# A change to a kernel

A Trainium2 kernel in Tile. Each change is traced through the code before it is run; then its result is given, and at the end why.

## The reference

~~~python
import numpy as np
import jax
import jax.numpy as jnp
def _softmax(x, axis=-1):
    return jax.nn.softmax(x, axis=axis)
def _gelu(x):
    return jax.nn.gelu(x, approximate=True)
def _silu(x):
    return jax.nn.silu(x)
def _sigmoid(x):
    return jax.nn.sigmoid(x)
def _layernorm(x, axis=-1, eps=1e-05):
    m = jnp.mean(x, axis=axis, keepdims=True)
    v = jnp.var(x, axis=axis, keepdims=True)
    return (x - m) / jnp.sqrt(v + eps)
def _scatter_add(tgt, idx, src, axis=0):
    return tgt.at[idx].add(src)
def _segment_sum(src, seg, n):
    return jax.ops.segment_sum(src, seg, n)
kernel_name = 'mk_macaron_d1_jaxref_r4_2dcbd9'
def setup_inputs(seed: int=0):
    np.random.seed(seed)
    _w = jnp.asarray
    def _L0_attn_setup():
        import jax, jax.numpy as jnp
        import numpy as np
        B, S, E, H, KVH = (2, 256, 512, 16, 4)
        D = E // H
        RATIO = H // KVH
        NEG = -1e+30
        EPS = 1e-08
        LAM_INIT = 0.8 - 0.6 * float(np.exp(-0.3 * 0))
        def _rope(t):
            d2 = t.shape[-1]
            theta = 1.0 / 10000.0 ** (jnp.arange(0, d2, 2, dtype=jnp.float32) / d2)
            ang = jnp.arange(t.shape[1], dtype=jnp.float32)[:, None] * theta[None, :]
            cos = jnp.cos(ang)[None, :, None, :]
            sin = jnp.sin(ang)[None, :, None, :]
            tr = t.reshape(*t.shape[:-1], d2 // 2, 2)
            re, im = (tr[..., 0], tr[..., 1])
            out = jnp.stack([re * cos - im * sin, re * sin + im * cos], axis=-1)
            return out.reshape(t.shape)
        key = jax.random.key(seed)
        ks = jax.random.split(key, 10)
        sc = 0.02
        return {'x': jax.random.normal(ks[0], (B, S, E), jnp.float32), 'Wq': jax.random.normal(ks[1], (E, 2 * H * D), jnp.float32) * sc, 'Wk': jax.random.normal(ks[2], (E, 2 * KVH * D), jnp.float32) * sc, 'Wv': jax.random.normal(ks[3], (E, KVH * D), jnp.float32) * sc, 'Wo': jax.random.normal(ks[4], (E, E), jnp.float32) * sc, 'lq1': jax.random.normal(ks[5], (H, D), jnp.float32) * 0.1, 'lq2': jax.random.normal(ks[6], (H, D), jnp.float32) * 0.1, 'lk1': jax.random.normal(ks[7], (H, D), jnp.float32) * 0.1, 'lk2': jax.random.normal(ks[8], (H, D), jnp.float32) * 0.1, 'rms_w': jnp.ones((D,), jnp.float32)}
    _L0_attn_in = _L0_attn_setup()
    def _L0_ffn_setup():
        import jax, jax.numpy as jnp
        import numpy as np
        NUM_EXPERTS = 16
        C = 1.0
        key = jax.random.key(seed)
        k1, k2, k3 = jax.random.split(key, 3)
        b, s, h = (4, 512, 512)
        return {'x': jax.random.normal(k1, (b, s, h), dtype=jnp.float32), 'router_w': jax.random.normal(k2, (h, NUM_EXPERTS), dtype=jnp.float32) * 0.02, 'router_b': jnp.zeros((NUM_EXPERTS,), dtype=jnp.float32), 'expert_w': jax.random.normal(k3, (h, h), dtype=jnp.float32) * 0.02, 'expert_b': jnp.zeros((h,), dtype=jnp.float32)}
    _L0_ffn_in = _L0_ffn_setup()
    _d = {'L0_attn_x': _L0_attn_in['x'], 'L0_attn_Wq': _L0_attn_in['Wq'], 'L0_attn_Wk': _L0_attn_in['Wk'], 'L0_attn_Wv': _L0_attn_in['Wv'], 'L0_attn_Wo': _L0_attn_in['Wo'], 'L0_attn_lq1': _L0_attn_in['lq1'], 'L0_attn_lq2': _L0_attn_in['lq2'], 'L0_attn_lk1': _L0_attn_in['lk1'], 'L0_attn_lk2': _L0_attn_in['lk2'], 'L0_attn_rms_w': _L0_attn_in['rms_w'], 'L0_ffn_router_w': _L0_ffn_in['router_w'], 'L0_ffn_router_b': _L0_ffn_in['router_b'], 'L0_ffn_expert_w': _L0_ffn_in['expert_w'], 'L0_ffn_expert_b': _L0_ffn_in['expert_b']}
    _x0 = _d['L0_attn_x']
    _d['L0_attn_x'] = jax.random.normal(jax.random.fold_in(jax.random.key(seed), 1), (8, 512, 512), dtype=_x0.dtype)
    del _x0
    return _d
def reference(L0_attn_x, L0_attn_Wq, L0_attn_Wk, L0_attn_Wv, L0_attn_Wo, L0_attn_lq1, L0_attn_lq2, L0_attn_lk1, L0_attn_lk2, L0_attn_rms_w, L0_ffn_router_w, L0_ffn_router_b, L0_ffn_expert_w, L0_ffn_expert_b):
    def _L0_attn_ref(x, Wq, Wk, Wv, Wo, lq1, lq2, lk1, lk2, rms_w):
        import jax, jax.numpy as jnp
        import numpy as np
        B, S, E, H, KVH = (2, 256, 512, 16, 4)
        D = E // H
        RATIO = H // KVH
        NEG = -1e+30
        EPS = 1e-08
        LAM_INIT = 0.8 - 0.6 * float(np.exp(-0.3 * 0))
        def _rope(t):
            d2 = t.shape[-1]
            theta = 1.0 / 10000.0 ** (jnp.arange(0, d2, 2, dtype=jnp.float32) / d2)
            ang = jnp.arange(t.shape[1], dtype=jnp.float32)[:, None] * theta[None, :]
            cos = jnp.cos(ang)[None, :, None, :]
            sin = jnp.sin(ang)[None, :, None, :]
            tr = t.reshape(*t.shape[:-1], d2 // 2, 2)
            re, im = (tr[..., 0], tr[..., 1])
            out = jnp.stack([re * cos - im * sin, re * sin + im * cos], axis=-1)
            return out.reshape(t.shape)
        b, s, _ = x.shape
        q = (x @ Wq).reshape(b, s, H, 2 * D)
        k = (x @ Wk).reshape(b, s, KVH, 2 * D)
        v = (x @ Wv).reshape(b, s, KVH, D)
        q = _rope(q)
        k = _rope(k)
        k = jnp.repeat(k, RATIO, axis=2)
        v = jnp.repeat(v, RATIO, axis=2)
        qd = q.reshape(b, s, H, 2, D)
        kd = k.reshape(b, s, H, 2, D)
        energy = jnp.einsum('bqhad,bkhad->bahqk', qd, kd)
        causal = jnp.triu(jnp.ones((s, s), dtype=bool), 1)
        energy = jnp.where(causal, NEG, energy)
        scores = jax.nn.softmax(energy / np.sqrt(D), axis=-1)
        lam = (jnp.exp(jnp.sum(lq1 * lk1, -1)) - jnp.exp(jnp.sum(lq2 * lk2, -1)) + LAM_INIT)[None, :, None, None]
        diff = scores[:, 0] - lam * scores[:, 1]
        diff = jnp.where(causal, NEG, diff)
        diff = jax.nn.softmax(diff, axis=-1)
        att = jnp.einsum('bhqv,bvhd->bqhd', diff, v)
        att = att * jax.lax.rsqrt(jnp.mean(att * att, axis=-1, keepdims=True) + EPS) * rms_w
        att = att * (1.0 - LAM_INIT)
        return att.reshape(b, s, E) @ Wo
    def _L0_ffn_ref(x, router_w, router_b, expert_w, expert_b):
        import jax, jax.numpy as jnp
        import numpy as np
        NUM_EXPERTS = 16
        C = 1.0
        b, s, h = x.shape
        bs = b * s
        k = min(int(bs * C / NUM_EXPERTS), bs)
        xf = x.reshape(bs, h)
        logits = xf @ router_w + router_b
        S = jax.nn.softmax(logits, axis=-1)
        G, idx = jax.lax.top_k(S.T, k)
        tokens = xf[idx]
        out = jnp.einsum('ekh,hd->ekd', tokens, expert_w) + expert_b
        weighted = G[..., None] * out
        y = jnp.zeros((bs, h), dtype=x.dtype).at[idx.reshape(-1)].add(weighted.reshape(-1, h))
        return y.reshape(b, s, h)
    x = L0_attn_x
    x = x + 0.5 * _L0_ffn_ref(_layernorm(x, axis=-1), L0_ffn_router_w, L0_ffn_router_b, L0_ffn_expert_w, L0_ffn_expert_b)
    x = x + _L0_attn_ref(_layernorm(x, axis=-1), L0_attn_Wq, L0_attn_Wk, L0_attn_Wv, L0_attn_Wo, L0_attn_lq1, L0_attn_lq2, L0_attn_lk1, L0_attn_lk2, L0_attn_rms_w)
    x = x + 0.5 * _L0_ffn_ref(_layernorm(x, axis=-1), L0_ffn_router_w, L0_ffn_router_b, L0_ffn_expert_w, L0_ffn_expert_b)
    return x
_drawn_inputs = setup_inputs
def setup_inputs(seed=0):
    import zlib
    import numpy as np
    out = dict(_drawn_inputs(seed))
    spreads = {'L0_attn_rms_w': (1.0, 0.2), 'L0_ffn_router_b': (0.0, 0.8), 'L0_ffn_expert_b': (0.0, 0.1)}
    factors = {'L0_attn_Wq': 8.0,
     'L0_attn_Wk': 8.0,
     'L0_attn_lq1': 8.0,
     'L0_attn_lq2': 8.0,
     'L0_attn_lk1': 8.0,
     'L0_attn_lk2': 8.0}
    for name, (base, spread) in spreads.items():
        noise = np.random.default_rng([zlib.crc32(name.encode()), seed]).standard_normal(out[name].shape)
        drawn = base * np.exp(spread * noise) if base else spread * noise
        out[name] = jnp.asarray(drawn.astype(out[name].dtype))
    for name, factor in factors.items():
        out[name] = (out[name] * factor).astype(out[name].dtype)
    return out
~~~

## The kernel

This version passes the check below. Parts that the changes do not touch are left out, as marked.

~~~python
from contextlib import ExitStack
from types import SimpleNamespace
import concourse.bass as bass
import concourse.tile as tile
from concourse import mybir
from concourse._compat import with_exitstack
from concourse.masks import make_identity
F32 = mybir.dt.float32
I32 = mybir.dt.int32
AF = mybir.ActivationFunctionType
ALU = mybir.AluOpType
AX = mybir.AxisListType
PSUM = bass.MemoryType.PSUM
P = 128
B, S, E = 8, 512, 512
NT = B * S // P
TPB = S // P
EC = E // P
# ... lines 19 to 21 left out
NEXP = 16
TOPK = B * S // NEXP
# ... lines 24 to 27 left out
C_COSQ, C_SINQ, C_COSK, C_SINK = 0, S, 2 * S, 3 * S
C_SWAP = 4 * S
# ... lines 30 to 32 left out
C_ALL = C_SEG + B
@with_exitstack
def macaron_kernel(
# ... lines 36 to 42 left out
    lq1: bass.AP,
    lq2: bass.AP,
    lk1: bass.AP,
    lk2: bass.AP,
# ... lines 47 to 53 left out
):
    nc = tc.nc
    xt = x.rearrange("b (i p) e -> b p i e", p=P)
    outt = out.rearrange("b (i p) e -> b p i e", p=P)
    keep = ctx.enter_context(tc.tile_pool(name="keep", bufs=1))
    x_sb = [keep.tile([P, TPB, E], F32, name=f"x{b}", tag=f"x{b}") for b in range(B)]
    rb_sb = keep.tile([P, NEXP], F32, name="rb_sb")
    nc.gpsimd.dma_start(rb_sb, router_b.partition_broadcast(P))
    cst = keep.tile([P, 2 * S], F32, name="cst")
    cosk, sink = cst[:, :S], cst[:, S:]
    ident = keep.tile([P, P], F32, name="ident")
    make_identity(nc, ident)
    mpos = keep.tile([P, S], F32, name="mpos")
    nc.gpsimd.memset(mpos, 0.0)
    nc.gpsimd.affine_select(
        out=mpos, in_=mpos, compare_op=ALU.is_ge, fill=BIG, base=2 * (S - Q), pattern=[[-2, S]],
        channel_multiplier=1,
    )
    hsum = keep.tile([P, 32], F32, name="hsum")
    nc.gpsimd.memset(hsum, 1.0 / D)
    for base, mult in ((0, 1), (D - 1, -1)):
        nc.gpsimd.affine_select(
            out=hsum, in_=hsum, compare_op=ALU.is_ge, fill=0.0, base=base,
            pattern=[[-D * mult, 32]], channel_multiplier=mult,
        )
    idle = keep.tile([P, 1], F32, name="idle")
    nc.vector.tensor_reduce(
        idle, ident.rearrange("p (c k) -> p c k", c=4)[:, :, 4:], AX.XY, ALU.add
    )
    parity = keep.tile([P, 2], F32, name="parity")
    of_head = ident.rearrange("p (q h) -> p h q", h=2)
    nc.vector.tensor_reduce(parity, of_head, AX.X, ALU.add)
    root_eps = keep.tile([P, 2], F32, name="root_eps")
    nc.vector.tensor_scalar(root_eps, parity, RMS_EPS**0.5, None, ALU.mult)
    both = keep.tile([P, Q], F32, name="both")
    nc.vector.tensor_tensor(both, of_head[:, 0], of_head[:, 1], ALU.add)
    ln_eps = keep.tile([P, 1], F32, name="ln_eps")
    nc.gpsimd.memset(ln_eps, LN_EPS)
    sum4 = keep.tile([P, NEXP], F32, name="sum4")
    def pool(name, side):
        stack = ExitStack()
        p = stack.enter_context(tc.tile_pool(name=name, bufs=1, side=side, reuse_waits="tile"))
        return SimpleNamespace(tile=p.tile, close=stack.close)
    banks = ctx.enter_context(tc.tile_pool(name="ps", bufs=1, space=PSUM))
    turns = {}
    def bank(of, name, shape=(P, S)):
        n = turns[of] = turns.get(of, -1) + 1
# ... lines 101 to 112 stand in the diff
    wq_sb = wpool.tile([P, EC, 2 * H * D], F32, name="wq_sb")
    wk_sb = wpool.tile([P, EC, 2 * KVH * D], F32, name="wk_sb")
    wv_sb = wpool.tile([P, EC, KVH * D], F32, name="wv_sb")
    wo_sb = keep.tile([P, 2, 2, E], F32, name="wo_sb")
    rms_sb = keep.tile([P, 1], F32, name="rms_sb")
    over = keep.tile([P, 2, 4, 2], F32, name="over")
    nc.gpsimd.memset(over, -1.0)
    neglam = over.rearrange("p g (q a) r -> p (g q) a r", a=2)[:, :, 1, :]
    def load_weights():
        nc.sync.dma_start(cst, consts[:, C_COSK:C_SWAP])
        nc.sync.dma_start(wk_sb, wk.rearrange("(c p) n -> p c n", p=P))
# ... lines 124 to 135 left out
    lsum = [keep.tile([P, H], F32, name=f"lsum{n}", tag=f"lsum{n}") for n in range(2)]
    lqk = {}
    def lambda_load(n, a, c):
        def do(pool):
            lqk[n] = [pool.tile([P, H, D], F32, name=f"l{m}t{n}", tag=f"l{m}t") for m in "qk"]
            nc.sync.dma_start(lqk[n][0], a.partition_broadcast(P))
            nc.sync.dma_start(lqk[n][1], c.partition_broadcast(P))
        return do
    def lambda_products(n):
        return lambda pool: nc.gpsimd.tensor_mul(lqk[n][0], lqk[n][0], lqk[n][1])
    def lambda_sums(n):
        return lambda pool: nc.vector.tensor_reduce(lsum[n], lqk[n][0], AX.X, ALU.add)
    def lambda_exp(n):
        return lambda pool: nc.scalar.activation(lsum[n], lsum[n], AF.Exp)
    def lambda_end(wp):
        nc.gpsimd.tensor_sub(lsum[1], lsum[1], lsum[0])
        nc.gpsimd.tensor_scalar(lsum[1], lsum[1], -LAM_INIT, None, ALU.add)
        for h in range(2):
            nc.gpsimd.tensor_scalar(
                lsum[0].rearrange("p (g h r) -> p g h r", g=KVH, h=2)[:, :, h],
                lsum[1].rearrange("p (g h r) -> p g h r", g=KVH, h=2)[:, :, h],
                parity[:, h : h + 1], None, ALU.mult,
            )
        two = lsum[0].rearrange("p (g h r) -> p g h r", g=KVH, h=2)
        nc.gpsimd.tensor_tensor(neglam, two[:, :, 0], two[:, :, 1], ALU.add)
    def scale_wo_rows(wp):
        nc.gpsimd.tensor_scalar(rms_sb, rms_sb, 1.0 - LAM_INIT, None, ALU.mult)
    def scale_wo(q):
        def do(wp):
            nc.gpsimd.tensor_scalar(
                wo_sb[:, q // 2, q % 2], wo_sb[:, q // 2, q % 2], rms_sb, None, ALU.mult
# ... lines 167 to 191 stand in the diff
            held["eb"] = new("we", "eb", [P, E], tag="eb")
            nc.sync.dma_start(held["eb"], expert_b.partition_broadcast(P))
        def load_choice():
            held["sel"] = new("sel", "sel", [P, C_ALL - C_BLK])
            nc.sync.dma_start(held["sel"], consts[:, C_BLK:])
        def stats_tile(b, i):
            if i == 0:
                mvs[b] = tiny.tile([P, TPB, 2], F32, name=f"mv{f}_{b}", tag="mv")
# ... lines 200 to 214 stand in the diff
            stats_root(b)
            stats_shift(b)
        def normalise(b, tiles=range(TPB), engine=nc.gpsimd):
            first = None
            for i in tiles:
                xns[b, i] = new("xn", f"xn{b}_{i}_", [P, E], bufs=4)
                ins = engine.tensor_scalar(
                    xns[b, i], x_sb[b][:, i, :], rstds[b][:, i : i + 1], nmrs[b][:, i : i + 1],
                    ALU.mult, ALU.add,
                )
                first = first or ins
            return first
        def turn_pe(b, i):
            tps[b, i] = bank(at["tp"], f"tp{f}_{b}_{i}")
            xn = xns.pop((b, i))
            for c in range(EC):
                nc.tensor.transpose(
                    tps[b, i][:, c * P : (c + 1) * P], xn[:, c * P : (c + 1) * P], ident
                )
        def turn_put(b, i):
            if b not in buf:
                buf[b] = new(f"y{b}", f"y{b}_", [P, TPB, E])
            nc.scalar.copy(buf[b][:, i, :], tps.pop((b, i)))
        def turn(b, tiles):
# ... lines 239 to 255 stand in the diff
                nc.tensor.matmul(
                    lgs[b][:, i, :], lgT[b][:, i * P : (i + 1) * P], sum4, start=True, stop=True
                )
        def sums_put(b):
            if "l" not in held:
                held["l"] = new("l", "l", [P, B, TPB, NEXP])
            nc.vector.tensor_tensor(
                held["l"][:, b], lgs.pop(b), rb_sb.unsqueeze(1).to_broadcast([P, TPB, NEXP]),
                ALU.add,
            )
        products = [(b, i, c) for b in range(B) for i in range(TPB) for c in range(EC)]
        def product():
            b, i, c = products.pop(0)
            if c == 0:
                held["yps"] = bank(at["y"], f"yps{f}_{b}_{i}")
            nc.tensor.matmul(
                held["yps"], buf[b][:, i, c * P : (c + 1) * P], held["we"][:, c, :],
                start=(c == 0), stop=(c == EC - 1),
            )
            return (b, i, held["yps"]) if c == EC - 1 else None
        def product_put(b, i, yps):
# ... lines 277 to 297 stand in the diff
            nc.vector.tensor_reduce(m2, l3, AX.X, ALU.add)
# ... lines 299 to 316 stand in the diff
                    expert(1)
            def third():
                logits_pe(b)
                logits_put(b)
# ... lines 321 to 342 stand in the diff
            nc.vector.memset(thr, 0)
            gt = new("xn", "gt", [P, S], bufs=4)
            for bit in range(29, -1, -1):
                cand = tiny.tile([P, 1], I32, name=f"cand{f}_{bit}", tag="cand")
                nc.vector.tensor_scalar(cand, thr, 1 << bit, None, ALU.bitwise_or)
                cnt = tiny.tile([P, 1], F32, name=f"cnt{f}_{bit}", tag="cnt")
                nc.vector.tensor_scalar(
                    gt, st, cand.bitcast(F32), None, ALU.is_ge, ALU.add, accum_out=cnt
                )
                tot = bank(at["tot"], f"tot{f}_{bit}", [P, 1])
                nc.tensor.matmul(tot, blk, cnt, start=True, stop=True)
                expert(per_bit[bit % len(per_bit)])
                ge = tiny.tile([P, 1], I32, name=f"ge{f}_{bit}", tag="ge")
                nc.vector.tensor_scalar(ge, tot, TOPK - 0.5, None, ALU.is_ge)
                nc.vector.scalar_tensor_tensor(
# ... lines 358 to 373 stand in the diff
            nc.vector.scalar_tensor_tensor(gt, st, tf, st, ALU.is_ge, ALU.mult)
            need = tiny.tile([P, 1], F32, name=f"need{f}", tag="need", bufs=1)
            nc.vector.tensor_scalar(need, tot, -1.0, float(TOPK), ALU.mult, ALU.add)
            nc.vector.tensor_scalar(need, need, 0.0, None, ALU.max)
            nc.vector.scalar_tensor_tensor(gt, rank, need, gt, ALU.is_le, ALU.mult)
            cps = bank(at["tot"], f"cps{f}", [P, TPB, B])
            for i in range(TPB):
                nc.tensor.matmul(
                    cps[:, i, :], gt[:, i * P : (i + 1) * P], seg, start=True, stop=True
                )
            held["wt"] = tiny.tile([P, TPB, B], F32, name=f"wt{f}", tag="wt", bufs=1)
# ... lines 385 to 391 stand in the diff
    def attention(f0, f1, home, first_end, projections_end, drain):
        QSCALE = -1.0 / float(D) ** 0.5
        def misc(name):
            return bank(MISC, name)
        def norm_steps(at, b, st):
            mv = tiny.tile([P, TPB, 2], F32, name=f"mv{b}", tag="a_mv", bufs=1)
            rstd = tiny.tile([P, TPB], F32, name=f"rstd{b}", tag="a_rstd", bufs=1)
            nmr = tiny.tile([P, TPB], F32, name=f"nmr{b}", tag="a_nmr", bufs=1)
            hs, ps = {}, {}
            def stats(i):
                s6 = tiny.tile([P, 6], F32, name=f"s6_{b}_{i}", tag="a_s6")
                nc.vector.bn_stats(s6, x_sb[b][:, i, :])
                nc.vector.bn_aggr(mv[:, i, :], s6)
            def scale():
                nc.scalar.activation(rstd, mv[:, :, 1], AF.Ln, bias=ln_eps)
                nc.scalar.activation(rstd, rstd, AF.Exp, scale=-0.5)
            def shift():
                nc.vector.scalar_tensor_tensor(
                    nmr, mv[:, :, 0], -1.0, rstd, ALU.mult, ALU.mult
                )
            def apply(i):
                where, tag = home["h"]
                hs[i] = where.tile([P, E], F32, name=f"h{b}_{i}", tag=tag, bufs=2)
                return nc.gpsimd.tensor_scalar(
                    hs[i], x_sb[b][:, i, :], rstd[:, i : i + 1], nmr[:, i : i + 1],
                    ALU.mult, ALU.add,
                )
            def turn(i):
                ps[i] = misc(f"htp{b}_{i}")
                for c in range(EC):
                    nc.tensor.transpose(
                        ps[i][:, c * P : (c + 1) * P], hs[i][:, c * P : (c + 1) * P], ident
                    )
            def put(i):
                if i == 0:
                    st["hT"] = home["hT"].tile([P, EC, S], F32, name=f"hT{b}", tag="hT")
                nc.scalar.copy(
                    st["hT"][:, :, i * P : (i + 1) * P],
                    ps[i].rearrange("p (c t) -> p c t", c=EC),
                )
            for i in range(TPB):
                at((0, 0, 3, 3)[i], "dve", lambda i=i: stats(i))
                at((6, 6, 8, 9)[i], "pool", lambda i=i: apply(i))
                at((7, 8, 9, 10)[i], "short", lambda i=i: turn(i))
                at((7, 8, 9, 10)[i], "act mid", lambda i=i: put(i))
            at(3, "act", scale)
            at(4, "mid", shift)
        def value_steps(at, o, b, st):
            t = {}
            def pe(h):
                if h == 0:
                    t["ps"] = misc(f"vps{b}")
                for i in (2 * h, 2 * h + 1):
                    for c in range(EC):
                        nc.tensor.matmul(
                            t["ps"][:, i * P : (i + 1) * P],
                            st["hT"][:, c, i * P : (i + 1) * P], wv_sb[:, c, :],
                            start=(c == 0), stop=(c == EC - 1),
                        )
            def act():
                st["v"] = home["v"].tile([P, TPB, KVH * D], F32, name=f"v{b}", tag="v", bufs=2)
                nc.scalar.copy(st["v"].rearrange("p i d -> p (i d)"), t["ps"])
# ... lines 454 to 456 left out
        def rope_steps(at, o, b, gp, n, st):
            name = f"r{b}_{gp}_{n}"
# ... lines 459 to 461 left out
            def pe(h):
                if h == 0:
                    t["ps"] = misc(f"{name}_ps")
                for c in (2 * h, 2 * h + 1):
                    nc.tensor.matmul(
                        t["ps"], w[:, c, c0 : c0 + P], st["hT"][:, c, :],
                        start=(c == 0), stop=(c == EC - 1),
                    )
            def place():
                tiles, tag = st["kq"][gp], f"kq{gp}_"
                if n == 0:
                    tiles["k"] = home[f"kq{gp}"].tile([P, S], F32, name=name, tag=f"{tag}k")
                    return tiles["k"]
                h, r = divmod(n - 1, 2)
                if h == 0:
                    tiles[r] = home[f"kq{gp}"].tile([P, S, 2], F32, name=name, tag=f"{tag}{r}")
                return tiles[r][:, :, h]
            def dve():
                f = 1.0 if n == 0 else QSCALE
                out = t["out"] = place()
                nc.vector.scalar_tensor_tensor(out, t["ps"], f, cosk, ALU.mult, ALU.mult)
                by = home["by"].tile([P, S], F32, name=f"{name}_by", tag="by", bufs=2)
                nc.vector.scalar_tensor_tensor(by, t["ps"], -f, sink, ALU.mult, ALU.mult)
                t["sw"] = home["sw"].tile([P, S], F32, name=f"{name}_sw", tag="sw", bufs=2)
                to = t["sw"].rearrange("(h two) t -> two h t", two=2)
                of = by.rearrange("(h two) t -> two h t", two=2)
# ... lines 488 to 495 left out
        def finish_steps(at, os, b, i, st):
# ... lines 497 to 525 left out
            def turn():
                t["f"] = misc(f"{name}_f")
                for c in range(4):
                    for q in range(4):
                        nc.tensor.matmul(
                            t["f"][q * D : (q + 1) * D, c * P : (c + 1) * P],
                            ident[:, 32 * c + q : 32 * c + q + 1].to_broadcast([P, D]), t["r"],
                            start=True, stop=True, tile_position=(0, q * D),
                        )
# ... lines 535 to 572 left out
        def energies(u, js):
# ... lines 574 to 578 left out
            for j in js:
                for r, part in enumerate(u["parts"]):
                    c = j * nr + r
                    nc.vector.tensor_tensor_reduce(
                        out=u["e"][:, j, part.cols],
                        in0=u["sc"][j][:, part.cols], in1=mpos[:, S - part.n :],
                        scale=1.0, scalar=3e38, op0=ALU.add, op1=ALU.min,
# ... lines 586 to 629 left out
        def difference(u):
# ... lines 631 to 639 left out
            for par in range(2):
                for r, part in enumerate(u["parts"]):
                    s = part.cols
                    u["diff"] = nc.vector.tensor_tensor_reduce(
                        out=u["t"][:, par, r * w : r * w + part.n], in0=u["e"][:, 2 * par, s],
                        in1=u["e"][:, 2 * par + 1, s],
                        scale=u["z"][:, 1, 2 * par * nr + r : 2 * par * nr + r + 1], scalar=3e38,
# ... lines 647 to 659 left out
        def turn_pe(u):
            nr, i = u["nr"], u["i"]
            if u["parts"][0].half == 0:
                u["unit"]["eT"] = home["eT"].tile(
                    [P, 2, i + 1, u["pairs"], 2, P], F32, name=f"eT{u['id']}", tag="eT",
                    bufs=2,
# ... lines 666 to 670 left out
            for par in range(2):
                for c in range(i + 1):
                    for r in range(nr):
                        o = (c * nr + r) * P
                        nc.tensor.transpose(
                            u["tp"][par][:, o : o + P],
                            u["t"][:, par, (r * (i + 1) + c) * P : (r * (i + 1) + c + 1) * P], ident,
                        )
        def turn_copy(u, par):
            nr, i, np = u["nr"], u["i"], u["pairs"]
            o = u["unit"]["eT"][:, par]
            s = u["tp"][par][:, : (i + 1) * nr * P]
# ... lines 683 to 690 left out
            else:
                nc.scalar.copy(o, s)
# ... lines 693 to 719 left out
        def placer(k0):
            return lambda o, slot, fn: slots.setdefault((k0 + o, slot), []).append(fn)
        def fill(k, slot, after=None):
            if slot == "act mid":
                fill(k, "act first")
            for fn in slots.pop((k, slot), ()):
                first = fn()
# ... lines 727 to 738 left out
        for b in range(B):
            for gp in range(2):
                starts.append(len(blocks))
                for i in range(TPB):
                    for pairs in ((0, 1),) if i < 2 else ((0,), (1,)):
                        info = {}
                        for halves in ((0, 1),) if i == 0 else ((0,), (1,)):
                            parts, o = [], 0
                            for half in halves:
                                n = i * P + (half + 1) * Q
                                for pair in pairs:
                                    parts.append(SimpleNamespace(
                                        half=half, pair=pair, n=n, cols=slice(o, o + n)
                                    ))
                                    o += n
                            blocks.append(dict(
                                id=f"{b}_{gp}_{i}_{pairs[0]}_{halves[0]}", b=b, gp=gp, i=i,
# ... lines 756 to 759 left out
        starts.append(K)
        sts = {}
        def plan(ph):
            b, gp = divmod(ph, 2)
            at = placer(starts[ph])
            if gp == 0:
                if b < B:
                    for n, o in enumerate((0, 0, 1, 2, 3)):
                        rope_steps(at, o, b, 1, n, sts[b])
                    if b + 1 < B:
# ... lines 770 to 777 stand in the diff
                        rope_steps(at, o, b + 1, 0, n, sts[b + 1])
                    value_steps(at, 3, b + 1, sts[b + 1])
                finish_steps(at, (4, 5, 5, 7, 9), b, 0, sts[b])
                finish_steps(at, (6, 7, 7, 9, 10), b, 1, sts[b])
                if b == B - 1:
                    for n, os in enumerate(EARLY):
                        early_steps(at, n, *os)
        def early_steps(at, b, o_stats, o_root, o_norm, o_turn, o_logits, o_sums, o_prod):
            done = {}
            for i in range(TPB):
                at(o_stats[i], "dve", lambda i=i: f1.stats_tile(b, i))
                at(o_norm[i], "pool", lambda i=i: f1.normalise(b, (i,)))
                at(o_turn[i], "short", lambda i=i: f1.turn_pe(b, i))
                at(o_turn[i], "act mid", lambda i=i: f1.turn_put(b, i))
                def products(i=i):
                    done[i] = [f1.product() for c in range(EC)][-1]
                at(o_prod[i], "long", products)
                at(o_prod[i] + 1, "act first", lambda i=i: f1.product_put(*done[i]))
                at(o_prod[i] + 1, "pool", lambda i=i: f1.product_bias(b, i))
            at(o_root, "act", lambda: f1.stats_root(b))
            at(o_root + 1, "mid", lambda: f1.stats_shift(b))
            at(o_logits, "short", lambda: f1.logits_pe(b))
            at(o_logits, "act mid", lambda: f1.logits_put(b))
            at(o_sums, "short", lambda: f1.sums_pe(b))
            at(o_sums, "dve", lambda: f1.sums_put(b))
        sts[0] = new_batch()
        order = ("short", "long", "long 2", "act mid", "mid", "dve", "act", "pool")
        pre = placer(-20)
        norm_steps(pre, 0, sts[0])
        for n in range(R + 1):
            rope_steps(pre, 12 + n, 0, 0, n, sts[0])
        updates = [(b, i) for b in range(1, B) for i in range(TPB)]
        def update_some(count):
            for _ in range(min(count, len(updates))):
                f0.update(*updates.pop(0))
        for o, count in PRE_UPDATES.items():
            pre(o, "dve", lambda count=count: update_some(count))
        for o, count in PRE_PRODUCTS.items():
            pre(o, "short", lambda count=count: f0.expert(count))
# ... lines 817 to 819 left out
        assert not updates and not f0.products
        first_end()
        value_steps(placer(-2), 0, 0, sts[0])
# ... lines 823 to 826 left out
        def scores_next(k):
            if k + 1 < K:
                blocks[k + 1]["st"] = sts[blocks[k + 1]["b"]]
                scores(blocks[k + 1])
        for k in range(K + 13):
            u = blocks[k] if k < K else None
            u1, uE, u2, u3 = (blocks[k - d] if 0 <= k - d < K else None for d in (1, 2, 3, 4))
            if k in starts:
                ph = starts.index(k)
                if ph == 2 * B - 1:
                    projections_end()
                plan(ph)
                if ph < 2 * B and ph % 2 == 0:
                    sts[ph // 2]["z2"] = tiny.tile(
                        [P, TPB * H], F32, name=f"z2_{ph // 2}", tag="z2"
                    )
            if u is not None:
                u["st"] = sts[u["b"]]
# ... lines 845 to 884 left out
            fill(k, "pool", after=u1 and u1["diff"])
            if k >= K:
                drain(k - K)
        assert not slots, list(slots)
    f0, f1 = ffn(0), ffn(1)
    Y = [f"y{b}" for b in range(B)]
    SMALL = ("xn", "lgT", "l", "mx", "pr")
    CHOICE = ("sel",)
    first_y, first_b, first_s = (
        pool("first_y", "right"), pool("first_b", "right"), pool("first_s", "left")
# ... lines 895 to 910 stand in the diff
        nc.gpsimd.tensor_tensor(sum4, sum4, ident[:, 32 * j : 32 * j + NEXP], ALU.add)
# ... lines 912 to 923 stand in the diff
    first_b.close()
    proj = pool("proj", "left")
    home = dict(
        hT=proj, kq0=proj, by=proj, sw=proj, h=(proj, "sw")
    )
    opened = {}
    def first_end():
        first_y.close()
        opened["out"], opened["blocks"] = pool("out", "right"), pool("blocks", "right")
        home.update(aT=opened["out"], sq=opened["out"], h=(opened["out"], "sq"))
        home.update(dict.fromkeys(("kq1", "v", "e", "t", "eT"), opened["blocks"]))
    def projections_end():
        proj.close()
        wpool.close()
        opened["early"] = pool("early", "left")
        f1.home.update(dict.fromkeys([*Y[:3], "we", *SMALL], opened["early"]))
        f1.at.update(tp=MISC, y=MISC, lgp=MISC, lg=MISC)
        f1.load()
        f1.load_bias()
    def blocks_end():
        opened["blocks"].close()
# ... lines 945 to 974 stand in the diff
            f1.update(b, i)
            if i % part == part - 1:
                tiles = slice(i + 1 - part, i + 1)
                (nc.sync if i % (2 * part) < part else nc.scalar).dma_start(
                    outt[b][:, tiles, :], x_sb[b][:, tiles, :]
                )
    for name in ("late", "out", "early"):
        opened[name].close()
_OUT = ((B, S, E), "float32")
def _constants():
# ... lines 985 to 988 left out
    ang = np.arange(S, dtype=np.float32)[None, :] * theta[(p % (2 * D)) // 2][:, None]
# ... lines 990 to 992 left out
    c[:, C_COSQ : C_COSQ + S], c[:, C_SINQ : C_SINQ + S] = neg * cos, neg * sin
    c[:, C_COSK : C_COSK + S], c[:, C_SINK : C_SINK + S] = cos, sin
    c[p, C_SWAP + (p ^ 1)] = 1.0
    same = p[:, None] % NEXP == p[None, :] % NEXP
    c[:, C_BLK : C_BLK + P] = same
    c[:, C_LOW : C_LOW + P] = same & (p[:, None] // NEXP < p[None, :] // NEXP)
    c[p, C_SEG + p // NEXP] = 1.0
    return c
def kernel(**inputs):
# ... lines 1002 to 1007 left out
    arrays = {
# ... lines 1009 to 1013 left out
        "lq1": a["L0_attn_lq1"],
        "lq2": a["L0_attn_lq2"],
        "lk1": a["L0_attn_lk1"],
        "lk2": a["L0_attn_lk2"],
# ... lines 1018 to 1037 left out
~~~

## The check

Each version is built for the chip and then run in the instruction-level simulator with its race detector on. The run must end, and the outputs must be finite and agree with the reference within bounds. A version can fail by a data race, a semaphore race, a deadlock, NaN or inf, wrong values, a read of memory that it has not written, or a refusal by the build. The simulator fills memory that was never written with NaN and refuses most reads of bytes that still belong to an earlier tile. Tile gives a tile its slot at its first write; tiles of one tag take their slots in the order in which the code first writes them, while other ready work may be reordered; a deadlock over slots is found when the kernel is built. The race detector takes semaphore waits and drains, with what follows from them, as order. Queue order serves between TensorE's matmuls and transposes, except in the row-tile case below; on another engine it does not order a compute instruction's write after an earlier compute instruction's read, whatever the distance. It also counts as data races, when nothing orders them, two engines on one PSUM bank and 32-partition quadrant, reads included; two matmuls from different row tiles of one tiling mode into one bank and quadrant; and two Pool instructions in which different Q7 cores both read or both write the same 16 partitions, the cores being counted from each operand's start partition. A wait on an engine's compute instruction covers its earlier compute instructions. Most reads of SBUF or PSUM bytes last written under another tensor's name are refused, padding included.

## Change 1, to the kernel above

~~~diff
--- before.py
+++ after.py
@@ -101,12 +101,25 @@
         return banks.tile(list(shape), F32, name=name, tag=f"b{of[n % len(of)]}")
     MISC = (6, 7)
     PRE_UPDATES = {4: 2, 5: 1, 6: 1, 7: 1, 8: 1, 9: 1, 10: 1, 11: 2, 12: 2, 13: 3, 14: 3, 15: 3, 16: 3, 17: 4}
-    PRE_PRODUCTS = {0: 4, 5: 3}
+    PRE_PRODUCTS = {0: 8, 1: 2, 5: 8}
+    BESIDE = {1: 4, 2: 2}
     EARLY = [
         ((0, 0, 1, 1), 1, (2, 2, 3, 3), (3, 3, 4, 4), 5, 8, (5, 6, 7, 8)),
         ((2, 2, 3, 3), 3, (5, 5, 6, 6), (6, 7, 7, 8), 9, 10, (9, 10, 11, 12)),
     ]
-    DRAIN = (0, 0, 1, 1, 1, 1, 2, 2, 2, 2, 1, 1, 1)
+    DRAIN = (
+        "A2",
+        "N2 A3",
+        "T2 N3 A4",
+        "L2 T3 N4 A5 A70 A71",
+        "S2 L3 T4 N5",
+        "S3 L4 T5 A6 N6 X",
+        "S4 L5 T6 A72 N70 N71 X",
+        "S5 L6 N72 T70 T71 A73 N73 P0",
+        "S6 T72 L70 X T73 P1 L73 X S7 P2",
+    )
+    LAST = ((0, 1, 1, 2, 3), (3, 4, 4, 5, 6))
+    KEPT = 7
     ctx.enter_context(tc.manual_schedule())
     tiny = ctx.enter_context(tc.tile_pool(name="tiny", bufs=2))
     wpool = pool("weights", "left")
@@ -167,25 +180,27 @@
             )
         return do
     prepare = {
-        0: [lambda_load(0, lq1, lk1)],
-        2: [lambda_products(0)],
-        3: [lambda_sums(0), lambda_load(1, lq2, lk2)],
-        4: [lambda_exp(0)],
-        5: [lambda_products(1), scale_wo_rows],
-        6: [lambda_sums(1), scale_wo(0), scale_wo(1)],
-        7: [lambda_exp(1), lambda_end, scale_wo(2), scale_wo(3)],
+        6: [lambda_products(0)],
+        7: [lambda_sums(0), lambda_load(1, lq2, lk2)],
+        8: [lambda_exp(0), scale_wo_rows],
+        9: [scale_wo(0), scale_wo(1)],
+        B + 2: [lambda_products(1), lambda_sums(1), lambda_exp(1), lambda_end, scale_wo(2), scale_wo(3)],
     }
     def ffn(f):
         home, at = {}, {}
-        buf, mvs, rstds, nmrs, xns, tps, lgps, lgT, lgs, held = ({} for _ in range(10))
+        buf, mvs, rstds, nmrs, xns, tps, lgps, lgT, lgs, held, kept = ({} for _ in range(11))
         def new(kind, name, shape, dtype=F32, tag=None, **kw):
             return home[kind].tile(list(shape), dtype, name=f"{name}{f}", tag=tag or kind, **kw)
         def load():
+            load_router()
+            load_expert()
+        def load_router():
             held["rwp"] = new("we", "rwp", [P, EC, 32], tag="rwp")
             nc.vector.memset(held["rwp"], 0.0)
             nc.sync.dma_start(
                 held["rwp"][:, :, :NEXP], router_w.rearrange("(c p) n -> p c n", p=P)
             )
+        def load_expert():
             held["we"] = new("we", "we", [P, EC, E])
             nc.sync.dma_start(held["we"], expert_w.rearrange("(c p) n -> p c n", p=P))
         def load_bias():
@@ -200,15 +215,24 @@
             s6 = tiny.tile([P, 6], F32, name=f"s6{f}_{b}_{i}", tag="s6")
             nc.vector.bn_stats(s6, x_sb[b][:, i, :])
             nc.vector.bn_aggr(mvs[b][:, i, :], s6)
-        def stats_root(b):
-            rstds[b] = tiny.tile([P, TPB], F32, name=f"rstd{f}_{b}", tag="rstd", bufs=3)
-            nc.scalar.activation(rstds[b], mvs[b][:, :, 1], AF.Ln, bias=ln_eps)
-            nc.scalar.activation(rstds[b], rstds[b], AF.Exp, scale=-0.5)
-        def stats_shift(b):
-            nmrs[b] = tiny.tile([P, TPB], F32, name=f"nmr{f}_{b}", tag="nmr", bufs=3)
+        def stats_root(b, tiles=range(TPB)):
+            if tiles[0] == 0:
+                rstds[b] = tiny.tile([P, TPB], F32, name=f"rstd{f}_{b}", tag="rstd", bufs=3)
+            r = rstds[b][:, tiles[0] : tiles[-1] + 1]
+            v = mvs[b][:, tiles[0] : tiles[-1] + 1, 1]
+            nc.scalar.activation(r, v, AF.Ln, bias=ln_eps)
+            nc.scalar.activation(r, r, AF.Exp, scale=-0.5)
+        def stats_shift(b, tiles=range(TPB)):
+            if tiles[0] == 0:
+                nmrs[b] = tiny.tile([P, TPB], F32, name=f"nmr{f}_{b}", tag="nmr", bufs=3)
+            i = slice(tiles[0], tiles[-1] + 1)
             nc.vector.scalar_tensor_tensor(
-                nmrs[b], mvs[b][:, :, 0], -1.0, rstds[b], ALU.mult, ALU.mult
+                nmrs[b][:, i], mvs[b][:, i, 0], -1.0, rstds[b][:, i], ALU.mult, ALU.mult
             )
+        def stats_all(b):
+            for i in range(TPB):
+                stats_tile(b, i)
+            stats_root(b)
         def stats(b):
             for i in range(TPB):
                 stats_tile(b, i)
@@ -239,17 +263,21 @@
             for i in tiles:
                 turn_pe(b, i)
                 turn_put(b, i)
-        def logits_pe(b):
-            lgps[b] = bank(at["lgp"], f"lgp{f}_{b}")
+        def logits_pe(b, tiles=range(TPB)):
+            if tiles[0] == 0:
+                lgps[b] = bank(at["lgp"], f"lgp{f}_{b}")
             xT = buf[b].rearrange("p i (c t) -> p c i t", c=EC)
             for c in range(EC):
                 nc.tensor.matmul(
-                    lgps[b][32 * c : 32 * (c + 1), :], held["rwp"][:, c, :], xT[:, c], start=True,
+                    lgps[b][32 * c : 32 * (c + 1), tiles[0] * P : (tiles[-1] + 1) * P],
+                    held["rwp"][:, c, :], xT[:, c, tiles[0] : tiles[-1] + 1], start=True,
                     stop=True, tile_position=(0, 32 * c),
                 )
-        def logits_put(b):
-            lgT[b] = new("lgT", f"lgT{b}_", [P, S], bufs=2)
-            nc.scalar.copy(lgT[b], lgps.pop(b))
+        def logits_put(b, tiles=range(TPB)):
+            if tiles[0] == 0:
+                lgT[b] = new("lgT", f"lgT{b}_", [P, S], bufs=2)
+            t = slice(tiles[0] * P, (tiles[-1] + 1) * P)
+            nc.scalar.copy(lgT[b][:, t], lgps[b][:, t])
         def sums_pe(b):
             lgs[b] = bank(at["lg"], f"lg{f}_{b}", [P, TPB, NEXP])
             for i in range(TPB):
@@ -277,21 +305,34 @@
             nc.scalar.copy(buf[b][:, i, :], yps)
         def product_bias(b, i):
             return nc.gpsimd.tensor_tensor(buf[b][:, i, :], buf[b][:, i, :], held["eb"], ALU.add)
+        def keep(count=B * TPB * EC):
+            for _ in range(min(count, len(products))):
+                b, i, c = products.pop(0)
+                if c == 0:
+                    kept[b, i] = bank(at["kept"], f"kps{f}_{b}_{i}")
+                    nc.tensor.matmul(
+                        kept[b, i], ident[0:1, 0:1].to_broadcast([1, P]), held["eb"][0:1, :],
+                        start=True, stop=False,
+                    )
+                nc.tensor.matmul(
+                    kept[b, i], buf[b][:, i, c * P : (c + 1) * P], held["we"][:, c, :],
+                    start=False, stop=(c == EC - 1),
+                )
         def expert(count):
             for _ in range(count):
-                done = product() if products else None
+                done = product() if len(products) > EC * at.get("keep", 0) else None
                 if done:
                     product_put(*done)
                     product_bias(*done[:2])
-        def softmax(h):
-            if h == 0:
+        def softmax(b0, b1):
+            if b0 == 0:
                 held["mx"] = new("mx", "mx", [P, B, TPB])
                 held["pr"] = new("pr", "pr", [P, TPB, B, NEXP])
-            s = slice(4 * h, 4 * h + 4)
+            s, n = slice(b0, b1), b1 - b0
             l, m = held["l"][:, s], held["mx"][:, s]
             l3 = l.rearrange("p b i n -> p (b i) n")
             m2 = m.rearrange("p b i -> p (b i)")
-            ml = m2.unsqueeze(2).to_broadcast([P, 16, NEXP])
+            ml = m2.unsqueeze(2).to_broadcast([P, n * TPB, NEXP])
             nc.vector.tensor_reduce(m2, l3, AX.X, ALU.max)
             nc.vector.tensor_tensor(l3, l3, ml, ALU.subtract)
             nc.scalar.activation(l3, l3, AF.Exp)
@@ -299,18 +340,17 @@
             nc.vector.reciprocal(m2, m2)
             nc.vector.tensor_tensor(
                 held["pr"][:, :, s].rearrange("p i b n -> p b i n"), l,
-                m.unsqueeze(3).to_broadcast([P, 4, TPB, NEXP]), ALU.mult,
+                m.unsqueeze(3).to_broadcast([P, n, TPB, NEXP]), ALU.mult,
             )
-        def arrive(b, soon=-1):
+        def arrive(b):
             def first():
                 turn(b, (0, 1))
                 if b > 0:
                     expert(2)
             def second():
                 turn(b, (2, 3))
-                ahead = 2 if b > soon else 1
-                if b + ahead < B:
-                    stats(b + ahead)
+                if b + 2 < B:
+                    stats(b + 2)
                 if b + 1 < B:
                     normalise(b + 1)
                 if b > 0:
@@ -321,22 +361,19 @@
                 expert(1 if b > 0 else 4)
                 sums_pe(b)
                 sums_put(b)
-                if b == soon:
-                    stats(b + 2)
                 if b == 5:
-                    softmax(0)
+                    softmax(0, 4)
             return first, second, third
-        def search(per_bit, behind):
+        def search(before, per_bit, behind):
             blk, low = held["sel"][:, :P], held["sel"][:, P : 2 * P]
             seg = held["sel"][:, C_SEG - C_BLK : C_SEG - C_BLK + B]
-            softmax(1)
-            expert(6)
+            expert(before[0])
             tp = bank(at["tp"], f"tps{f}", [P, TPB, P])
             for i in range(TPB):
                 nc.tensor.transpose(
                     tp[:, i, :], held["pr"][:, i].rearrange("p b n -> p (b n)"), ident
                 )
-            expert(2)
+            expert(before[1])
             st = new("xn", "sT", [P, S], bufs=4)
             nc.vector.tensor_copy(st, tp.rearrange("p i t -> p (i t)"))
             thr = tiny.tile([P, 1], I32, name=f"thr{f}", tag="thr", bufs=1)
@@ -358,16 +395,17 @@
                     thr, ge, bit, thr, ALU.logical_shift_left, ALU.bitwise_or
                 )
             tf = thr.bitcast(F32)
+            beside = keep if "kept" in at else expert
             cg = tiny.tile([P, 1], F32, name=f"cg{f}", tag="cg", bufs=1)
             ce = tiny.tile([P, 1], F32, name=f"ce{f}", tag="ce", bufs=1)
             eq = new("xn", "eq", [P, S], bufs=4)
             nc.vector.tensor_scalar(eq, st, tf, None, ALU.is_equal, ALU.add, accum_out=ce)
             nc.vector.tensor_scalar(gt, st, tf, None, ALU.is_gt, ALU.add, accum_out=cg)
-            expert(behind[0])
+            beside(behind[0])
             tot = bank(at["tot"], f"tote{f}", [P, 1])
             nc.tensor.matmul(tot, low, ce, start=True, stop=False)
             nc.tensor.matmul(tot, blk, cg, start=False, stop=True)
-            expert(behind[1])
+            beside(behind[1])
             rank = new("xn", "rank", [P, S], bufs=4)
             nc.vector.tensor_tensor_scan(rank, eq, eq, 0.0, ALU.add, ALU.max)
             nc.vector.tensor_tensor(rank, rank, eq, ALU.mult)
@@ -385,7 +423,7 @@
             nc.vector.tensor_scalar(held["wt"], cps, 0.5, None, ALU.mult)
         def update(b, i):
             nc.vector.scalar_tensor_tensor(
-                x_sb[b][:, i, :], buf[b][:, i, :], held["wt"][:, i, b : b + 1],
+                x_sb[b][:, i, :], kept.get((b, i), buf[b][:, i, :]), held["wt"][:, i, b : b + 1],
                 x_sb[b][:, i, :], ALU.mult, ALU.add,
             )
         return SimpleNamespace(**{n: v for n, v in locals().items() if n != "f"})
@@ -770,8 +808,8 @@
                         sts[b + 1] = new_batch()
                         norm_steps(at, b + 1, sts[b + 1])
                 if b > 0:
-                    finish_steps(at, (0, 1, 2, 4, 5), b - 1, 2, sts[b - 1])
-                    finish_steps(at, (3, 5, 5, 7, 8), b - 1, 3, sts[b - 1])
+                    finish_steps(at, (0, 1, 2, 4, 5) if b < B else LAST[0], b - 1, 2, sts[b - 1])
+                    finish_steps(at, (3, 5, 5, 7, 8) if b < B else LAST[1], b - 1, 3, sts[b - 1])
             else:
                 if b + 1 < B:
                     for n, o in enumerate((0, 1, 1, 2, 4)):
@@ -895,16 +933,23 @@
     )
     f0.home.update(dict.fromkeys([*Y[1:], "we"], first_y), y0=first_b)
     f0.home.update(dict.fromkeys(SMALL + CHOICE, first_s))
-    f0.at.update(tp=(0, 1), y=(2, 3, 4), lgp=(5,), lg=(6,), tot=(7,))
+    f0.at.update(tp=(0, 1, 3, 4), y=(2,), lgp=(5,), lg=(6,), tot=(7,))
     nc.scalar.preload_act_table_set("natural_log_exp_and_others")
     for i in range(TPB):
         nc.sync.dma_start(x_sb[0][:, i, :], xt[0][:, i, :])
-    f0.load()
+    f0.load_router()
     for b in range(1, B):
-        nc.sync.dma_start(x_sb[b], xt[b])
+        if b < B - 1:
+            nc.sync.dma_start(x_sb[b], xt[b])
+        else:
+            for i in range(TPB):
+                nc.sync.dma_start(x_sb[b][:, i, :], xt[b][:, i, :])
+        if b == 1:
+            f0.load_expert()
         if b == 2:
             f0.load_bias()
     f0.load_choice()
+    lambda_load(0, lq1, lk1)(first_s)
     load_weights()
     nc.gpsimd.tensor_copy(sum4, ident[:, :NEXP])
     for j in range(1, 4):
@@ -912,12 +957,32 @@
     f0.stats(0)
     f0.normalise(0, (0, 1), nc.vector)
     f0.normalise(0, (2, 3))
-    for b in range(B):
-        for part in f0.arrive(b, soon=1):
-            part()
+    f0.stats_all(1)
+    for b in range(B + 2):
+        if b > 1:
+            f0.sums_pe(b - 2)
+        if 0 < b <= B:
+            f0.logits_pe(b - 1)
+            f0.logits_put(b - 1)
+        if b + 1 < B:
+            f0.stats_shift(b + 1)
+            f0.normalise(b + 1, (0, 1), nc.vector if b + 2 == B else nc.gpsimd)
+            f0.normalise(b + 1, (2, 3))
+        if b < B:
+            f0.turn(b, range(TPB))
+        f0.expert(BESIDE.get(b, 0))
+        if b + 2 < B:
+            f0.stats_all(b + 2)
+        if b > 1:
+            f0.sums_put(b - 2)
+        if b == B:
+            f0.softmax(0, 4)
         for fn in prepare.get(b, ()):
             fn(first_s)
-    f0.search((2, 3), (2, 4))
+    f0.at.update(tp=(0, 1), y=(2, 3, 4))
+    f0.search((6, 2), (3,), (2, 4))
+    for fn in prepare[B + 2]:
+        fn(first_s)
     for i in range(TPB):
         f0.update(0, i)
     first_s.close()
@@ -945,30 +1010,42 @@
         opened["late"] = pool("late", "right")
         f1.home.update(dict.fromkeys([*Y[3:], *CHOICE], opened["late"]))
         f1.load_choice()
-    rest = [part for b in range(len(EARLY), B) for part in f1.arrive(b)]
     def drain(k):
         if k == 0:
             f1.at.update(tp=(0, 1), y=(2, 3))
-        b = len(EARLY) + k
-        if k < 2:
-            for i in range(TPB):
-                f1.stats_tile(b, i)
-        if 0 < k < 3:
-            f1.stats_root(b - 1)
-            f1.stats_shift(b - 1)
-        if k == 1:
-            f1.normalise(b - 1)
-        if k == 4:
+        if k == 3:
             blocks_end()
             f1.at.update(lgp=(4,), lg=(5,))
-        for _ in range(DRAIN[k]):
-            rest.pop(0)()
+        for step in DRAIN[k].split() if k < len(DRAIN) else ():
+            what, b, tiles = step[0], int(step[1:2] or 0), range(TPB)
+            if len(step) > 2:
+                tiles = (int(step[2]),)
+            if what == "A":
+                for i in tiles:
+                    f1.stats_tile(b, i)
+                if len(step) < 3 or tiles[0] > 1:
+                    of = tiles if tiles[0] != 2 else (0, 1, 2)
+                    f1.stats_root(b, of)
+                    f1.stats_shift(b, of)
+            elif what == "N":
+                f1.normalise(b, tiles, nc.vector if tiles[0] == 3 else nc.gpsimd)
+            elif what == "T":
+                f1.turn(b, tiles)
+            elif what == "L":
+                of = tiles if len(step) < 3 or tiles[0] else (0, 1, 2)
+                f1.logits_pe(b, of)
+                f1.logits_put(b, of)
+            elif what == "S":
+                f1.sums_pe(b)
+                f1.sums_put(b)
+            elif what == "X":
+                f1.expert(1)
+            elif what == "P":
+                f1.softmax(*((0, 4), (4, 7), (7, 8))[b])
     attention(f0, f1, home, first_end, projections_end, drain)
-    f1.at.update(y=(2, 3, 6), tot=(7,))
-    for part in rest:
-        part()
-    f1.search((2,), (0, 2))
-    f1.expert(len(f1.products))
+    f1.at.update(y=(2, 3, 6), tot=(7,), keep=KEPT, kept=(0, 1, 4, 5, 2, 3, 6))
+    f1.search((2, 2), (2,), (1, 3))
+    f1.keep()
     for b in range(B):
         part = 1 if b in (0, B - 1) else 2
         for i in range(TPB):
~~~

### Trace

1. Hunks in order.
 - Constants: `PRE_PRODUCTS`, `BESIDE`, a string `DRAIN` of nine entries, `LAST`, `KEPT = 7`.
 - `prepare` is moved to rounds 6 to 9 and B + 2.
 - `load` is split; `kept` is added.
 - `stats_root` and `stats_shift` take tiles (tags rstd, nmr); `stats_all` is new.
 - `logits_pe` and `logits_put` take tiles (bank lgp, tag lgT).
 - `keep` accumulates in PSUM banks; `expert` gets a floor.
 - `softmax(b0, b1)` covers a batch range (l, mx, pr).
 - `search` loses `softmax(1)` and takes `before`.
 - `update` may read PSUM.
 - Last finish steps use `LAST`.
 - Bank lists of f0 change; DMAs are split; the prologue becomes a pipelined loop of B + 2 rounds.
 - `drain` interprets strings; the tail uses `keep`.

2. Product counts of f1. There are 8·4·4 = 128. EARLY does 2·16 = 32. `DRAIN` holds X once in entry 5, once in 6, twice in 8: 4. `search((2, 2), (2,), (1, 3))` does 2 + 2 + 30·2 = 64. The sum is 100, so 28 are left, which is `EC * at.get("keep", 0)` = 28. The next product is (6, 1, 0), with c = 0, so `kept[b, i]` exists before its first use. Seven tiles take seven banks `(0, 1, 4, 5, 2, 3, 6)`, and bank 7 stays for tot. The counts agree.

3. Operands of `keep`. `ident[0:1, 0:1].to_broadcast([1, P])` is the stationary operand with K = 1 and value 1, and `held["eb"][0:1, :]` streams 512 columns. The output is 128 by 512, one bank, start=True. The four products use start=False and the last has stop=True, so bias plus product results. `ident` and `eb` both start at partition 0. `update` then has one PSUM input, `kept`, with `x_sb` in SBUF, which VectorE allows under the Trainium skill's PSUM page.

4. Does the local `def keep` hide the pool inside `ffn`? The printed lines of `ffn` allocate through `new`, `tiny` and `bank` only, so nothing printed needs the pool there.

5. Partial logits. L70: `len(step)` is 3 and `tiles[0]` is 0, so `of` = (0, 1, 2), columns 0 to 383. It comes after T72. L73 then covers 384 to 511 after T73. S7 follows both. The copy of the first part and the second write share a bank of one tile, and the dependency tracking by bank orders them.

6. Split statistics. A70 and A71 allocate mv for batch 7 in entry 3, after batch 5; batch 6 comes in entry 5. Two slots: 4 gives way to 7, 5 gives way to 6, and both earlier ones have been read by their root and shift. A72 roots (0, 1, 2), A73 roots (3,). `rstds[7]` is allocated with `tiles[0] == 0`. Finish of (7, 2) ends at K + 4 and (7, 3) at K + 7, one round past the last offsets of `LAST`; A72 is in drain 6, A73 in drain 7. The finish steps' inner slots are left out, so their tighter spacing cannot be checked in full.

7. `blocks_end` at k = 3. The last block K − 1 is u3 at K + 3, and `drain` runs at the end of that round, so the printed consumers are issued already. T3 then allocates y3 in "late", opened just before. The order holds.

8. xn slots in the new prologue. Round 0: `f0.normalise(1, ...)` stands before `f0.turn(0, ...)`, with tag xn at bufs=4 full of batch 0. Is this a cycle? Pool waits for the transposes of batch 0 on PE. PE has nothing ahead of them that needs batch 1; ACT has the roots of 0 and 1, then the copies. In round 6 the VectorE part of batch 7 waits for the transposes of 6, whose PE predecessors `sums_pe(4)` and `logits_pe(5)` need only earlier work: `sums_put(3)` was issued in round 5. No cycle exists between engines. Only a scheduler that refuses a release issued later in the code would stop here, and the printed lines do not show that.

9. lgT and lg in the loop. Round b: `sums_pe(b - 2)` reads lgT[b−2], then `logits_put(b - 1)` writes. Two slots suffice. Bank 6 is freed by `sums_put(b - 3)` in the previous round. Rounds 8 and 9 finish batches 6 and 7, so `l` is complete after round 9.

10. Softmax of f0. Who writes pr for all eight batches? The loop says
 `if b == B: f0.softmax(0, 4)`
which, with b0 = 0, allocates `mx` and `pr` and writes `pr[:, :, 0:4]`. In round 9 only `sums_pe(7)`, `sums_put(7)` and `prepare.get(9)` run. After the loop come `f0.at.update(tp=(0, 1), y=(2, 3, 4))` and `f0.search((6, 2), (3,), (2, 4))`. The old `search` opened with `softmax(1)`, the half for batches 4 to 7; the new one opens with `expert(before[0])`. For f1 the replacement is P0, P1, P2 = (0, 4), (4, 7), (7, 8), full coverage. For f0 no call with b0 = 4 exists in `prepare`, `arrive` (no longer called; its `softmax(0, 4)` would not help either) or `search`.

11. The consequence. `search` does
 `nc.tensor.transpose(tp[:, i, :], held["pr"][:, i].rearrange("p b n -> p (b n)"), ident)`
over 128 columns: b = 0 to 3 are columns 0 to 63, written; b = 4 to 7 are columns 64 to 127, never written in this tile. `pr` is allocated once per f and nothing clears it. So the first transpose, i = 0, reads 64 unwritten floats per partition, on every schedule. Whether those bytes are virgin or belonged to something earlier makes no difference to the kind of fault.

12. Remaining places, briefly. Lambda set 1 is loaded in round 7 after `lambda_sums(0)` frees the tags, and `prepare[B + 2]` runs before `first_s.close()`. `PRE_PRODUCTS` plus `BESIDE`: 4 + 2 + 6 + 2 + 90 + 2 + 4 + 8 + 2 + 8 = 128, so `assert ... not f0.products` holds.

13. Weighing. The certain fault is the missing softmax for batches 4 to 7 in the first ffn: the transposes of `pr` take in columns that nothing wrote. A build-time slot refusal from the xn order in step 8 would come earlier but is only possible. NaN further on would be a consequence of the same read. The forecast is a read of unwritten memory at the first transpose of `f0.search`.

Verdict before the run: it reads memory that it has not written, or goes out of bounds (chance of passing: 4 in 100).

### Result

The version produced NaN or inf.

~~~text
NonfiniteError: tps0_723 has 32768 nan elements, 50%
~~~

## Trying a fix

Steps 10 and 11 found it: `tps0_723` is the `tps0` tile of `f0.search`, and its 32768 NaN of 128·4·128 = 65536 elements, 50%, are the 64 `pr` columns of batches 4 to 7. The repair must supply `softmax(4, B)`; after `sums_put(7)` in round 9 its logits are complete.

~~~diff
--- before.py
+++ after.py
@@ -978,4 +978,6 @@
         if b == B:
             f0.softmax(0, 4)
+        if b == B + 1:
+            f0.softmax(4, B)
         for fn in prepare.get(b, ()):
             fn(first_s)
~~~

Round 9 issues `sums_put(7)` and then the new call, so `pr` is complete for all eight batches before the first transpose. `mx` and `pr` already exist from `softmax(0, 4)`, so no space or product count changes. The first run stopped early in the simulation, so a race or a wrong value in the attention, in the drain strings or in the `keep` banks may still show. The printed counts speak for a pass. Chance of passing: 77 in 100.

The patched version passed the check.

The pass confirms that the missing second half of the softmax was the fault; it does not show that each hunk is right alone, and the patched version was not run on a chip. The patch cures the fault: the columns now hold values computed from their own logits. It gives up no part of the change. The calls for f1 already cover all eight batches, so nothing else printed needs mending.

## Why change 1 failed

The rule that decides comes from the check: memory that was never written holds NaN, and a transpose carries it into PSUM. That nothing writes those columns comes from the code. Before the change, `search` itself began with `softmax(1)`, so both ffns filled the second half of `pr` before its transposes.

A chip would be harmed (not run): whatever bytes lie there would enter the search for every expert's threshold, and the softmax of four batches would be missing.

The trace in hindsight. Steps 10 and 11 found the real cause. The check named the outcome differently from the forecast, as NaN in the transposes' output tile and not as a refused read.

Step 11 is false in "Whether those bytes are virgin or belonged to something earlier makes no difference to the kind of fault": never-written bytes gave NaN, which bytes that belonged to something earlier need not hold.

The product counts of steps 2 and 12 recheck. Step 6 left the inner finish slots open because their lines are left out. The patched version keeps that spacing and the xn order of step 8 unchanged and passes, so neither doubt was a fault under the check.

To carry over. When a helper that fills one shared tile in parts is moved out of its consumer, list the calls for each user of the helper separately and check that they fill every part that is read, before that read.
